# A change to a kernel

A Trainium2 kernel in raw Bass. Each change is traced through the code before it is run; then its result is given, and at the end why.

## The inputs

From the reference program:

~~~python
kernel_name = 'mk_xattn_ffn_d1_seqx_r8_4426e5'
~~~

The reference program's inputs, by name, type and shape:

~~~text
x: float32 [64, 128, 128]
ctx_1024: float32 [64, 120, 128]
mask_BxS2_bf0: bool [64, 120]
L0_xattn_Wq: float32 [128, 128]
L0_xattn_bq: float32 [128]
L0_xattn_Wk: float32 [128, 128]
L0_xattn_bk: float32 [128]
L0_xattn_Wv: float32 [128, 128]
L0_xattn_bv: float32 [128]
L0_xattn_Wo: float32 [128, 128]
L0_xattn_bo: float32 [128]
L0_ffn_Wr: float32 [8, 128]
L0_ffn_W1: float32 [8, 128, 512]
L0_ffn_b1: float32 [8, 512]
L0_ffn_W2: float32 [8, 512, 128]
L0_ffn_b2: float32 [8, 128]
~~~

## The kernel

This version passes the check below. Parts that the changes do not touch are left out, as marked.

~~~python
from contextlib import ExitStack
import concourse.bass as bass
from concourse import mybir
F32 = mybir.dt.float32
F32R = mybir.dt.float32r
U32 = mybir.dt.uint32
I32 = mybir.dt.int32
BF16 = mybir.dt.bfloat16
ALU = mybir.AluOpType
ACT = mybir.ActivationFunctionType
AX = mybir.AxisListType
P = 128
MASKED = -float(2**100)
EPS = 1e-5
class At:
    def __init__(self, pair, parity):
        self.pair, self.parity = pair, parity
    def __add__(self, k):
        n = self.parity + k
        return At(self.pair + n // 2 if n // 2 else self.pair, n % 2)
    def count(self, each, more=0):
        return self.pair * (2 * each) + (self.parity * each + more)
    def uses(self, each, more=0):
        return self.pair * each + (each + more)
def moe_attention(nc, x, ctx, mask, Wq, bq, Wk, bk, Wv, bv, Wo, bo, Wr, W1, b1, W2, b2, out):
    B, S, D = x.shape
    KL = ctx.shape[1]
    E, _, HID = W1.shape
    H, DH = 16, 8
    G, J = 4, 4
    R = 32
    HI2, MHI, MLO, MSK = 16, 24, 25, 26
    NCH = B // 2
    HC = HID // P
    TB = 512
    NTOK = B * S
    TN = TB // P
# ... lines 38 to 40 left out
    ROW = D + 4
# ... lines 42 to 44 left out
    N2 = 2 * S
    K2 = 2 * KL
    KW = 256
    with ExitStack() as st:
        sb = lambda name, shape, dt=F32: st.enter_context(nc.sbuf_tensor(name, shape, dt))
        sem = lambda name: st.enter_context(nc.semaphore(name))
        two = lambda name: [sem(f"{name}{k}") for k in range(2)]
        xres = sb("xres", [P, B, D])
# ... lines 53 to 55 left out
        rows = [sb(f"rows{k}", [P, 2, 2, ROW]) for k in range(2)]
        xcT = [sb(f"xcT{k}", [P, N2 + KW]) for k in range(2)]
# ... lines 58 to 65 left out
        vs = [v[0:KL] for v in vs_all]
# ... lines 67 to 75 left out
        wq3 = [sb(f"wq{k}", [P, G, J, R], F32R) for k in ("hi", "lo")]
        wk3 = [sb(f"wk{k}", [P, G, J, R], F32R) for k in ("hi", "lo")]
        wst = ots[1][:].rearrange("p g (j r) -> p g j r", j=J)
        wraw = sb("wraw", [P, 4, D])
        brow = sb("brow", [3, 2, D])
        bst = [p[0:3].rearrange("p g (j r) -> p g j r", j=J) for p in pt_all]
        augw = part[0][0:3, :].rearrange("p (g j r) -> p g j r", g=G, j=J)
        aug = [sb(f"aug{k}", [3, G, J, R], F32R) for k in "qk"]
        augx = [sb(f"augx{k}", [3, KW], F32R) for k in range(2)]
        ones2 = sb("ones2", [2, N2], F32R)
        masku = sb("masku", [B, KL], mask.dtype)
        maskf = sb("maskf", [B, KL], F32R)
        keep = sb("keep", [3, 1])
        rowsel = [sb(f"rowsel{k}", [P, 1]) for k in "qk"]
        bvb = sb("bvb", [P, 2, D])
        bob = sb("bob", [P, D])
        ident = sb("ident", [P, P])
        wrT = sb("wrT", [P, E])
        wrraw = sb("wrraw", [E, D])
        stats = sb("stats", [P, 4, 6])
        mv = sb("mv", [P, 4, 2])
# ... lines 97 to 100 left out
        yy = sb("yy", [P, 4])
        vyy = sb("vyy", [P, 4])
        top = sb("top", [P, 2, 8])
        topd = sb("topd", [P, 2, 8])
        tope = sb("tope", [P, 2, 8])
# ... lines 106 to 112 stand in the diff
        taken2 = sb("taken2", [P, E], BF16)
        before = sb("before", [P, E], BF16)
        tri = sb("tri", [P, P], BF16)
        trif = sb("trif", [P, P])
        ones = sb("ones", [P, P], BF16)
# ... lines 118 to 124 left out
        zrows = sb("zrows", [P, TN, ROW])
# ... lines 126 to 139 left out
        bsb = sb("bsb", [P, E, HC + 1])
        wsp = sb("wsp", [P, 2, 2, HID], F32R)
        hid = sb("hid", [P, 2, HID])
        braw = hid[0:E * (HC + 1), 0, 0:P]
        b1tile = [sb(f"b1tile{k}", [P, HC]) for k in range(2)]
# ... lines 145 to 150 stand in the diff
        xTh, xTl = ([kflat[k][:, 4 * HID + i * TB:4 * HID + (i + 1) * TB] for k in range(2)] for i in range(2))
        hhl = flat(qb[0], "p b g j q").rearrange("p (k c t) -> p k c t", k=2, c=HC)
        xrow = [rows[k][:].rearrange("p a b w -> p (a b) w") for k in range(2)]
        yT = flat(ots[0], "p g q")
        yrow = [vs_all[0][:, k].rearrange("p h r -> p (h r)").rearrange("p (n d) -> p n d", n=TN) for k in range(2)]
        NY = 4
        wflat = flat(wsp, "p k w n").bitcast(F32).rearrange("p (k b d) -> p k b d", k=NY, b=TN)
        yin = [pt_all, [wflat[:, k] for k in range(NY)]]
        bank = [st.enter_context(nc.psum_tensor(f"bank{k}", [P, 512], F32)) for k in range(8)]
        wide = bank[0:3]
        scores = bank[3:5]
        heads = bank[5]
        small = bank[6:8]
        ysum = (bank[5], bank[7])
        w_in, w_in2 = sem("w_in"), sem("w_in2")
        x_in, ctx_in = two("x_in"), two("ctx_in")
        mask_in, mask_f, mask_dram = sem("mask_in"), sem("mask_f"), sem("mask_dram")
        mask_row = two("mask_row")
        ident_done, pool_done = sem("ident_done"), sem("pool_done")
        prep = sem("prep")
        wr_T, prep2 = sem("wr_T"), sem("prep2")
        lnx_done, ln2_done, ln_chain, dve_chain = sem("lnx_done"), sem("ln2_done"), sem("ln_chain"), sem("dve_chain")
        tx_full, tx_taken, hi_done, hl_done, xbo_done = (sem(k) for k in ("tx_full", "tx_taken", "hi_done", "hl_done", "xbo_done"))
# ... lines 174 to 182 left out
        pos_full, pos_taken, pos_chain, pos_done, hot_done, kept = (
            sem(k) for k in ("pos_full", "pos_taken", "pos_chain", "pos_done", "hot_done", "kept"))
# ... lines 185 to 189 left out
        xt_full, xt_hi, xt_lo, id_done, idn_done = (sem(k) for k in ("xt_full", "xt_hi", "xt_lo", "id_done", "idn_done"))
        h_full, h_hi, h_val, h_lo = sem("h_full"), sem("h_hi"), sem("h_val"), sem("h_lo")
        yt_full, yt_taken, yr_full, yr_taken = sem("yt_full"), sem("yt_taken"), sem("yr_full"), sem("yr_taken")
        y_in, fin_a, fin_b = [sem(f"y_in{k}") for k in range(4)], sem("fin_a"), sem("fin_b")
        xd = nc.dram_tensor("xd", (SPARE + TB, ROW), F32, kind="Internal").ap()
        yd = nc.dram_tensor("yd", (2 * NTOK, D), F32, kind="Internal").ap()
        wd = nc.dram_tensor("wd", (E, P, 4 * HID), F32R, kind="Internal").ap()
# ... lines 197 to 203 stand in the diff
                body(At(pair, 1), None)
            for s in range(NCH - 4, NCH + 2):
                body(At(s // 2, s % 2), s)
        def tiles(eng, body):
            for t in range(-1, 4):
                body(At(t // 2, t % 2), t)
            with eng.Fori(2, NT // 2 - 1) as pair:
                body(At(pair, 0), None)
                body(At(pair, 1), None)
            for t in range(2 * (NT // 2 - 1), NT + 1):
                body(At(t // 2, t % 2), t)
        WSLOTS = {n: e for e, n in enumerate((0, 1, *range(NCH - 4, NCH + 2)))}
        def alone(eng, semaphore, value):
            if not isinstance(value, int):
                value = eng.to_reg(value)
                eng.wait_ge(ident_done, 2)
            eng.wait_ge(semaphore, value)
        def has(n, ahead):
            return n is None or 0 <= n + ahead < NT
        def third(n, ahead):
            return n is None or n + ahead >= 2
        def exists(s, back):
            return s is None or 0 <= s + back < NCH
# ... lines 227 to 232 stand in the diff
                sp.dma_start(brow[:, k, :], b.rearrange("(a n) -> a n", a=1).to_broadcast([3, D])).then_inc(w_in, 16)
            sp.dma_start(wrraw[:, :], Wr).then_inc(w_in, 16)
            sp.dma_start(masku[:, :], mask).then_inc(mask_in, 16)
            sp.dma_start(braw[0:E * HC, :], b1.rearrange("e (c p) -> (e c) p", p=P)).then_inc(b_in, 16)
            sp.dma_start(braw[E * HC:E * HC + E, :], b2).then_inc(b_in, 16)
# ... lines 238 to 251 stand in the diff
            sp.wait_ge(mask_dram, 16)
            sp.wait_ge(zrow_done, 2)
            sp.dma_start(xd[SPARE:SPARE + TB, :].rearrange("(p n) w -> p n w", p=P), zrows[:, :, :]).then_inc(spare_done, 16)
            def slot(s, n):
                if n in WSLOTS:
                    e = WSLOTS[n]
                    if e >= 1:
                        sp.wait_ge(wsplit, 2 * e)
                    sp.dma_start(hid[:, 0, :], W1[e]).then_inc(wraw_in, 16)
                    sp.dma_start(hid[:, 1, :].rearrange("p (c n) -> p c n", c=HC),
                                 W2[e].rearrange("(c p) n -> p c n", p=P)).then_inc(wraw_in, 16)
                if exists(n, 2):
                    c = s + 2
                    if n is None or n >= 0:
                        sp.wait_ge(w_full, s.count(12, 4))
                    if n is not None and n < 0:
                        sp.wait_ge(prep, 1)
                    sp.dma_start(augx[c.parity][2:3, 0:K2].bitcast(F32).rearrange("a (b k) -> a b k", b=2),
                                 maskd.bitcast(F32)[bass.ds(c.count(2), 2), :].rearrange("(a b) k -> a b k", a=1)).then_inc(mask_row[c.parity], 16)
                if exists(n, 4):
                    if exists(n, 2):
                        sp.wait_ge(lnx_done, s.count(1, 3))
                    load_x(s + 4)
                if exists(n, 3) and (n is None or n >= -1):
                    sp.wait_ge(tx_full, s.count(1, 2))
                    load_ctx(s + 3)
                if exists(n, 1):
                    c = s + 1
                    for ready, dense, blocks, done in ((2, ks, kb, kblk), (4, qs, qb, qblk)):
                        sp.wait_ge(w_free, c.count(12, ready))
                        if n is not None and n < 1:
                            sp.wait_ge(pool_done, 4)
                        for j in range(J):
                            src, dst = (x[c.parity][R * j:R * j + R] for x in (dense, blocks))
                            if blocks is qb:
                                src, dst = src.rearrange("p b g q -> p (b g) q"), dst.rearrange("p b g j q -> p (b g) j q")
                            sp.dma_start(dst[:, :, j, :].bitcast(F32), src.bitcast(F32)).then_inc(done[c.parity], 16)
                    sp.wait_ge(nm_split, c.count(2, 2))
                    sp.wait_ge(qblk[c.parity], c.uses(64))
                    for half in range(2):
                        row = MHI + half
                        sp.dma_start(qb[c.parity][row:row + 1].rearrange("a b g j q -> a (b g j) q").bitcast(F32),
                                     negm[c.parity][:, half, :].bitcast(F32)).then_inc(mrow[c.parity], 16)
                if n in WSLOTS:
                    sp.wait_ge(wsplit, 2 * (WSLOTS[n] + 1))
                    sp.dma_start(wd[WSLOTS[n]].bitcast(F32), wsp[:].rearrange("p k w n -> p (k w n)").bitcast(F32)).then_inc(wsave, 16)
            slots(sp, slot)
            sp.wait_ge(tables, 1)
            for e in range(E):
                row = sp.value_load(tab_t[0:1, e:e + 1], min_val=0, max_val=SPARE - TB)
                sp.dma_start(xd[bass.ds(row, TB), :].rearrange("(p n) w -> p n w", p=P), zrows[:, :, :]).then_inc(tail_done, 16)
# ... lines 303 to 309 left out
            def step(t, n):
                ahead = range(0, 4) if n == -1 else (3,)
                for d in ahead:
                    if has(n, d - 1):
                        em = expert(t + (d - 1))
                    if has(n, d):
# ... lines 316 to 321 left out
                        sp.dma_start(xrow[f.parity][:, :, :],
                                     xd[bass.ds(row, TB), :].rearrange("(p n) w -> p n w", p=P)).then_inc(x_tile[f.parity], 16)
                        if third(n, d):
                            sp.wait_ge(h_full, f.count(HC, -HC))
                        sp.dma_start(wtile[f.parity][:, :, 0, :].bitcast(F32),
                                     wd.bitcast(F32)[bass.ds(e, 1)].rearrange("a p (k w n) -> (a p) k w n", k=2, w=2)[:, :, 0, :]).then_inc(w1_tile[f.parity], 16)
                    if has(n, d - 1):
# ... lines 329 to 331 left out
                        sp.dma_start(wtile[m.parity][:, :, 1, :].bitcast(F32),
                                     wd.bitcast(F32)[bass.ds(em, 1)].rearrange("a p (k w n) -> (a p) k w n", k=2, w=2)[:, :, 1, :]).then_inc(w2_tile[m.parity], 16)
                    if has(n, d):
                        if third(n, d):
                            sp.wait_ge(h_val, f.count(HC, -HC))
                        sp.dma_start(b1tile[f.parity][:, :], bsb[:, bass.ds(e, 1), 0:HC].rearrange("p a c -> p (a c)")).then_inc(w1_tile[f.parity], 16)
                    if has(n, d - 1):
                        if third(n, d - 1):
                            sp.wait_ge(yt_taken, m.count(1, -1))
                        sp.dma_start(b2tile[m.parity][:, :], bsb[:, bass.ds(em, 1), HC:HC + 1].rearrange("p a c -> p (a c)")).then_inc(w2_tile[m.parity], 16)
# ... lines 342 to 345 left out
            def load_y(k, q):
                for i in range(2):
                    sp.dma_start(yin[i][k][:, :, :],
                                 yd[bass.ds(q * TB + i * NTOK, TB), :].rearrange("(b t) d -> t b d", t=P)).then_inc(y_in[k], 16)
# ... lines 350 to 356 left out
        def _(pool):
            g = nc.gpsimd
            g.memset(ident[:, :], 0.0).then_inc(ident_done, 1)
            pool.wait_ge(ident_done, 1)
            g.affine_select(out=ident[:, :], in_=ident[:, :], compare_op=ALU.not_equal, fill=1.0, base=0,
                            pattern=[[-1, P]], channel_multiplier=1).then_inc(ident_done, 1)
# ... lines 363 to 365 left out
            g.memset(trif[:, :], 1.0).then_inc(kept, 1)
            pool.wait_ge(kept, 1)
            g.affine_select(out=trif[:, :], in_=trif[:, :], compare_op=ALU.is_gt, fill=0.0, base=0,
                            pattern=[[1, P]], channel_multiplier=-1).then_inc(kept, 1)
            g.memset(zrows[:, :, :], 0.0).then_inc(zrow_done, 1)
            pool.wait_ge(zrow_done, 1)
            g.memset(zrows[:, :, D:D + 1].bitcast(I32), NOWHERE).then_inc(zrow_done, 1)
            for k in range(2):
                g.memset(rows[k][:, :, :, D:ROW], 0.0).then_inc(kept, 1)
            g.iota(eidx[:, :], [[1, E]], base=0, channel_multiplier=0, allow_small_or_imprecise_dtypes=True).then_inc(kept, 1)
            g.iota(region[:, :], [[REGION, E]], base=0, channel_multiplier=0, allow_small_or_imprecise_dtypes=True).then_inc(kept, 1)
            g.iota(idf[:, :], [[S, 2], [NTOK, 2]], base=0, channel_multiplier=1, allow_small_or_imprecise_dtypes=True).then_inc(kept, 1)
            g.iota(thr[:], [[0, E], [TB, NTOK // TB]], base=0, channel_multiplier=0, allow_small_or_imprecise_dtypes=True).then_inc(kept, 1)
            g.iota(tix[:], [[1, NT], [0, E]], base=0, channel_multiplier=0, allow_small_or_imprecise_dtypes=True).then_inc(kept, 1)
            pool.wait_ge(kept, 9)
            def slot(s, n):
                if n in WSLOTS:
                    e = WSLOTS[n]
                    pool.wait_ge(wraw_in, 32 * (e + 1))
                    if e >= 1:
                        pool.wait_ge(wsave, 16 * e)
                    g.tensor_scalar(wsp[:, 0], hid[:], 1.0, 0.0, ALU.mult, ALU.add).then_inc(wsplit, 1)
                    pool.wait_ge(wsplit, 2 * e + 1)
                    g.tensor_tensor(wsp[:, 1], hid[:], wsp[:, 0], ALU.subtract).then_inc(wsplit, 1)
                if exists(n, 2):
                    c = s + 2
                    if n == -2:
                        pool.wait_ge(w_in2, 48)
                    alone(pool, lnx_done, c.count(1, 1))
                    for b in range(2):
                        xb = xres[:, bass.ds(c.count(2, b), 1), :]
                        last = g.tensor_tensor(xb, xb, bob[:, :].rearrange("p (a d) -> p a d", a=1), ALU.add)
                    last.then_inc(xbo_done, 1)
                if exists(n, 2):
                    k = c.parity
                    pool.wait_ge(tx_taken, c.count(1, 1))
                    if n is None or n >= 0:
                        alone(pool, w_full, s.count(12, 4))
                    g.tensor_scalar(xcTh[k][:, :], xcT[k][:, :], 1.0, 0.0, ALU.mult, ALU.add).then_inc(hi_done, 1)
                    alone(pool, hi_done, c.count(1, 1))
                    g.tensor_tensor(xcTl[k][:, :], xcT[k][:, :], xcTh[k][:, :], ALU.subtract).then_inc(hl_done, 1)
                if exists(n, -1):
                    r = s + -1
                    alone(pool, ln2_done, r.count(1, 1))
                    rw = rows[r.parity]
                    g.tensor_scalar(rw[:, :, 1, 0:D], rw[:, :, 0, 0:D], 1.0, 0.0, ALU.mult, ALU.add).then_inc(rows2, 1)
                    g.tensor_scalar(rw[:, :, :, D:D + 1].bitcast(I32).rearrange("p b k a -> p (b k a)"), idf[:, :], 1.0, 0.0, ALU.mult, ALU.add).then_inc(rows2, 1)
                    alone(pool, rows2, r.count(3, 2))
                    g.tensor_scalar(idf[:, :], idf[:, :], 1.0, float(N2), ALU.mult, ALU.add).then_inc(rows2, 1)
                    alone(pool, rows2, r.count(3, 3))
                if exists(n, -2):
                    r = s + -2
                    alone(pool, pos_done, r.count(1, 1))
                    for bk in range(4):
                        g.indirect_dma_start(xd, bass.IndirectOffsetOnAxis(ap=posi[r.parity][:, bk:bk + 1], axis=0),
                                             rows[r.parity][:, bk // 2, bk % 2, :], None,
                                             bounds_check=SPARE - 1, oob_is_err=False).then_inc(scat[r.parity], 16)
            slots(pool, slot)
            def keep_places(t, n, d):
                f = t + d
# ... lines 426 to 431 stand in the diff
                    keep_places(t, n, 1)
                if has(n, -1):
                    p = t + -1
                    k = p.parity
# ... lines 436 to 441 stand in the diff
                if has(n, -1):
                    alone(pool, idn_done, p.count(1, 1))
                    alone(pool, yr_taken, p.count(1, 1))
                    for j in range(TN):
                        g.indirect_dma_start(yd, bass.IndirectOffsetOnAxis(ap=idn[k][:, j:j + 1], axis=0), yrow[k][:, j, :], None,
# ... lines 447 to 449 left out
        def _(dve):
            v = nc.vector
            chain = [0]
            def link(ins):
                chain[0] += 1
                ins.then_inc(dve_chain, 1)
                dve.wait_ge(dve_chain, chain[0])
# ... lines 457 to 510 stand in the diff
                dve.wait_ge(ott_full, s.count(2, k + 1))
                if not first:
                    dve.wait_ge(on_done, s.count(2, k))
                v.reciprocal(rden[:].rearrange("p g j -> p (g j)"), src[:, :, DH]).then_inc(rc_done, 1)
                dve.wait_ge(rc_done, s.count(2, k + 1))
                if not first:
                    dve.wait_ge(ont_full, s.count(2, k))
                v.tensor_tensor(on[:], src[:, :, 0:DH],
                                rden[:].rearrange("p g (j a) -> p (g j) a", a=1).to_broadcast([P, H, DH]),
                                ALU.mult).then_inc(on_done, 1)
            def residual(m):
# ... lines 522 to 524 left out
                xb = xres[:, bass.ds(s.count(2, k), 1), :].rearrange("p a d -> p (a d)")
                v.tensor_tensor(xb, small[1][:, 0:D], xb, ALU.add).then_inc(x1_done, 1)
            def slot(s, n):
# ... lines 528 to 533 left out
                def unsplit(u):
# ... lines 535 to 542 left out
                    v.tensor_tensor(*views, ALU.subtract).then_inc(w_free, 1)
                def add_values():
                    dve.wait_ge(v_full, c.count(1, 1))
                    v.tensor_tensor(vs[k][:, :, :, 0:DH].rearrange("p b h d -> p (b h) d"),
                                    small[0][0:KL, 0:2 * D].rearrange("p (b h d) -> p (b h) d", b=2, h=H),
                                    bvb[0:KL].rearrange("p b (h d) -> p (b h) d", h=H), ALU.add).then_inc(v_taken, 1)
                def best(u):
                    b, gg = divmod(u, G)
                    dve.wait_ge(w_full, c.count(12, 5 + u))
                    v.tensor_reduce(mx[:, b, gg, :], wide[(4 + u) % 3][:, 0:J * KL].rearrange("p (j k) -> p j k", j=J),
                                    op=ALU.max, axis=AX.X).then_inc(w_free, 1)
# ... lines 554 to 571 left out
                def route(k):
# ... lines 573 to 577 left out
                    elif k == 1:
                        dve.wait_ge(top_exp, r.count(1, 1))
                        v.tensor_reduce(tsum[:, :], tope[:], op=ALU.add, axis=AX.X).then_inc(top_chain, 1)
# ... lines 581 to 583 left out
                    elif k == 3:
                        if exists(n, -3):
                            dve.wait_ge(pos_done, r.count(1))
                        for b in range(2):
                            last = v.tensor_tensor(hot[:, b], pick[:, 2 * b:2 * b + 2].rearrange("p (k a) -> p k a", a=1).to_broadcast([P, 2, E]),
                                                   eidx[:].rearrange("p (a e) -> p a e", a=1).to_broadcast([P, 2, E]), ALU.is_equal)
# ... lines 590 to 596 stand in the diff
                            dve.wait_ge(pos_chain, r.count(3))
                        v.tensor_tensor(taken[:], hot[:, :, 0, :], hot[:, :, 1, :], ALU.add).then_inc(top_chain, 1)
                    else:
                        dve.wait_ge(top_chain, r.count(6, 5))
                        v.tensor_tensor(taken2[:, :], taken[:, 0, :], taken[:, 1, :], ALU.add).then_inc(top_chain, 1)
                def position(k):
                    if not exists(n, -2):
                        return
                    if k == 0:
                        dve.wait_ge(pos_full, r.count(1, 1))
                        v.tensor_tensor(place[:], small[1][:, 16:16 + 2 * E].rearrange("p (b e) -> p b e", b=2),
                                        region[:].rearrange("p (a e) -> p a e", a=1).to_broadcast([P, 2, E]), ALU.add).then_inc(pos_taken, 1)
                        v.tensor_tensor(before[:, :], before[:, :], taken2[:, :], ALU.add).then_inc(pos_chain, 1)
# ... lines 610 to 615 left out
                    elif k == 2:
                        dve.wait_ge(pos_chain, r.count(3, 2))
                        v.tensor_reduce(posf[:, :], placed[:], op=ALU.add, axis=AX.X).then_inc(pos_chain, 1)
# ... lines 619 to 660 left out
                if exists(n, 3):
                    f = s + 3
                    dve.wait_ge(x_in[f.parity], f.uses(16))
# ... lines 664 to 683 left out
                if todo:
                    dve.wait_ge(ln_chain, (s + 3).count(LN, 2))
                    v.tensor_scalar(ve[:, :], mv[:, :, 1], EPS, None, ALU.add).then_inc(ln_chain, 1)
# ... lines 687 to 713 left out
                if exists(n, 1):
                    dve.wait_ge(nm_full, c.count(1, 1))
                    nsrc = small[0][0:J * G * 2, 0:S]
                    v.tensor_scalar(negm[k][:, 0, :], nsrc, -1.0, None, ALU.mult).then_inc(nm_split, 1)
                    dve.wait_ge(nm_split, c.count(2, 1))
                    v.scalar_tensor_tensor(negm[k][:, 1, :], nsrc, -1.0, negm[k][:, 0, :], ALU.mult, ALU.subtract).then_inc(nm_split, 1)
                if exists(n, -1):
                    alone(dve, rl_full, s.count(1))
                    lg = small[1][:, 0:2 * E].rearrange("p (b e) -> p b e", b=2)
                    if n != 1:
                        alone(dve, routed, s.count(1, -1))
                    for b in range(2):
                        last = v.max(top[:, b, :], lg[:, b, :])
                    last.then_inc(top_max, 1)
                    alone(dve, top_max, s.count(1))
                    for b in range(2):
# ... lines 730 to 735 stand in the diff
            link(v.tensor_tensor(over[:], cnt[:].rearrange("a (e j) -> a e j", j=1).to_broadcast([1, E, NTOK // TB]), thr[:], ALU.is_gt))
            link(v.tensor_reduce(cum[0][:, :], over[:], op=ALU.add, axis=AX.X))
            for k, step in enumerate((1, 2, 4)):
                old, new = cum[k], cum[k + 1]
                link(v.tensor_copy(new[:, 0:step], old[:, 0:step]))
                link(v.tensor_tensor(new[:, step:E], old[:, step:E], old[:, 0:E - step], ALU.add))
            link(v.tensor_tensor(past[:], tix[:], cum[3][:].rearrange("a (j e) -> a j e", j=1).to_broadcast([1, NT, E]), ALU.is_ge))
            link(v.tensor_reduce(tile_e[:, :], past[:], op=ALU.add, axis=AX.X))
            link(v.tensor_tensor(pastn[:], past[:], cum[0][:].rearrange("a (j e) -> a j e", j=1).to_broadcast([1, NT, E]), ALU.mult))
            link(v.tensor_reduce(tile_s[:, :], pastn[:], op=ALU.add, axis=AX.X))
            link(v.tensor_tensor(tile_r[0][:, :], tix[:, :, 0], tile_s[:, :], ALU.subtract))
            link(v.tensor_scalar(tile_r[1][:, :], tile_e[:, :], float(REGION), None, ALU.mult))
            link(v.scalar_tensor_tensor(tile_r[2][:, :], tile_r[0][:, :], float(TB), tile_r[1][:, :], ALU.mult, ALU.add))
            link(v.tensor_scalar(tab_r[:, :], tile_r[2][:, :], float(SPARE), None, ALU.min))
            link(v.tensor_scalar(tab_e[:, :], tile_e[:, :], float(E - 1), None, ALU.min))
            v.tensor_tensor(tab_t[:, :], cnt[:, :], region[0:1, :], ALU.add).then_inc(tables, 1)
            def lower(t, c):
                dve.wait_ge(h_val, t.count(HC, c + 1))
                v.tensor_tensor(hhl[:, 1, c, :], hid[:, c % 2, :], hhl[:, 0, c, :], ALU.subtract).then_inc(h_lo, 1)
            def lower_x(t):
                dve.wait_ge(xt_hi, t.count(1, 1))
                v.tensor_tensor(xTl[t.parity], bank[4][:, :], xTh[t.parity], ALU.subtract).then_inc(xt_lo, 1)
            def step(t, n):
                if n == -1:
                    lower_x(t + 1)
                for c in range(HC):
                    if has(n, 1):
                        lower(t + 1, c)
                    if c == 1 and has(n, 2):
                        lower_x(t + 2)
                    if c == 2 and has(n, -1):
                        p = t + -1
# ... lines 768 to 774 stand in the diff
                        dve.wait_ge(yr_full, t.count(1))
                    v.tensor_scalar(yT[:, :], ysum[t.parity][:, :], b2tile[t.parity][:, 0:1], None, ALU.add).then_inc(yt_taken, 1)
            tiles(dve, step)
            def combine(k, it):
                q = it * NY + k
                dve.wait_ge(y_in[k], it * 32 + 32)
# ... lines 781 to 792 stand in the diff
        @block.scalar
        def _(act):
            a = nc.scalar
            def halve(c, u, n):
                if n == -1 and u == 0:
                    act.wait_ge(prep, 1)
# ... lines 799 to 801 left out
                width, used = ((KW, K2), (N2, N2))[u // 2]
                dst, src = (w[:, 0:2 * width].rearrange("p (g n) -> p g n", g=2)[:, :, 0:used] for w in (part[u % 2], wide[u % 3]))
                a.activation(dst, src, ACT.Identity, scale=rowsel[1 - u // 2][:, 0:1]).then_inc(w_part, 1)
            def slot(s, n):
                c = s + 1
                if exists(n, 1):
                    halve(c, 0, n)
                    halve(c, 1, n)
                if exists(n, -1):
                    take_on(s, -1)
                for t in range(8):
                    if exists(n, 0):
                        act.wait_ge(b_full, s.count(8, t + 1))
                        if t >= NP:
                            act.wait_ge(pv_done, s.count(8, t - NP + 1))
                        elif n != 0:
                            act.wait_ge(pv_done, s.count(8, t - NP + 1))
                        a.activation(pt[t % NP][:].rearrange("p j q -> p (j q)"), scores[t % 2][0:KL, :], ACT.Exp,
                                     scale=SCALE).then_inc(exp_done, 1)
                    if t in (1, 2) and exists(n, 1):
                        halve(c, t + 1, n)
                    if t == 4 and exists(n, 0):
                        take_heads(s, 0, n)
                    if t == 2 and exists(n, 2):
                        f = s + 2
                        act.wait_ge(tx_full, f.count(1, 1))
                        if n is None or n >= 0:
                            act.wait_ge(hl_done, s.count(1, 1))
                            act.wait_ge(v_full, s.count(1, 1))
                        a.activation(xcT[f.parity][:, 0:N2 + K2], small[1][:, 0:N2 + K2], ACT.Copy).then_inc(tx_taken, 1)
                    if t == 6 and exists(n, 0):
                        take_on(s, 0)
                    if t == 6 and exists(n, -1):
                        act.wait_ge(x2t_full, s.count(1))
                        if n != 1:
                            act.wait_ge(rl_full, s.count(1, -1))
                        a.activation(x2s[:, :], small[0][:, 0:N2], ACT.Copy).then_inc(x2t_taken, 1)
                if exists(n, 0):
                    take_heads(s, 1, n)
                if exists(n, -1):
                    act.wait_ge(top_sub, s.count(1))
                    a.activation(tope[:].rearrange("p b e -> p (b e)"), topd[:].rearrange("p b e -> p (b e)"), ACT.Exp).then_inc(top_exp, 1)
# ... lines 844 to 848 left out
            def take_on(s, k):
# ... lines 850 to 854 left out
                a.activation(onT[:, :], small[1][:, 0:S], ACT.Copy).then_inc(ont_taken, 1)
            slots(act, slot)
            def upper_x(t, n, d):
                f = t + d
                act.wait_ge(xt_full, f.count(1, 1))
                if third(n, d):
                    act.wait_ge(h_full, f.count(HC, -HC))
                a.activation(xTh[f.parity], bank[4][:, :], ACT.Copy).then_inc(xt_hi, 1)
            def step(t, n):
# ... lines 864 to 866 left out
                for c in range(HC):
                    if has(n, 1):
# ... lines 869 to 871 left out
                        act.wait_ge(h_full, f.count(HC, c + 1))
                        a.activation(hhl[:, 0, c, :], bank[c][:, :], ACT.Gelu, bias=bias).then_inc(h_hi, 1)
                        if c >= 2 or n != -1:
                            act.wait_ge(h_lo, f.count(HC, c - 1))
                        a.activation(hid[:, c % 2, :], bank[c][:, :], ACT.Gelu, bias=bias).then_inc(h_val, 1)
# ... lines 877 to 879 left out
            with act.Fori(0, NQ) as q:
                act.wait_ge(fin_b, q + 1)
                act.dma_start(out[bass.ds(q * TN, TN), :, :].rearrange("b s d -> s b d"),
                              xres[:, bass.ds(q * TN, TN), :]).then_inc(out_done, 16)
            act.wait_ge(out_done, 16 * NQ)
        @block.tensor
        def _(pe):
            t_ = nc.tensor
            pe.wait_ge(ident_done, 2)
            pe.wait_ge(w_in, 7 * 16)
            pe.wait_ge(b_in, 32)
# ... lines 891 to 901 stand in the diff
                    pe.wait_ge(w_free, 1)
                if u == 0:
                    pe.wait_ge(hl_done, c.count(1, 1))
                    pe.wait_ge(mask_row[k], c.uses(16))
                for gg in range(2):
                    g = 2 * (u % 2) + gg
                    dst = wide[u % 3][:, gg * width:(gg + 1) * width]
                    hi, lo = (w[:, g].rearrange("p j r -> p (j r)") for w in halves)
# ... lines 910 to 912 left out
                    if u < 2:
                        last = t_.matmul(dst, am[0:3, g].rearrange("p j r -> p (j r)"), augx[k][0:3, :], start=False, stop=True)
                    else:
                        last = t_.matmul(dst, am[0:2, g].rearrange("p j r -> p (j r)"), ones2[0:2, :], start=False, stop=True)
# ... lines 917 to 931 left out
            def turn_on(s, k):
                pe.wait_ge(on_done, s.count(2, k + 1))
                t_.transpose(small[1][:, 0:S], on[:].rearrange("p h d -> p (h d)"), ident[:, :]).then_inc(ont_full, 1)
            def project_out(s, k):
                pe.wait_ge(ont_taken, s.count(2, k + 1))
                t_.matmul(small[1][:, 0:D], onT[:, :], wraw[:, 3, :], start=True, stop=True).then_inc(wo_full, 1)
# ... lines 938 to 961 left out
            def slot(s, n):
# ... lines 963 to 982 left out
                for t in range(8):
# ... lines 984 to 1042 left out
                    if exists(n, 1) and t == 7:
# ... lines 1044 to 1050 left out
                        t_.transpose(small[0][0:J * G * 2, 0:S], mx[:].rearrange("p b g j -> p (b g j)"), ident[:, :]).then_inc(nm_full, 1)
# ... lines 1052 to 1064 left out
            t_.matmul(small[0][:, 0:E], ones[:, :], before[:, :], start=True, stop=True).then_inc(cnt_full, 1)
# ... lines 1066 to 1073 left out
            def step(t, n):
# ... lines 1075 to 1077 left out
                for c in range(HC):
                    cs = slice(c * P, (c + 1) * P)
                    if has(n, 0):
# ... lines 1081 to 1085 left out
                        pe.wait_ge(h_hi, t.count(HC, c + 1))
                        t_.matmul(y[:, :], w[:, 0, 1, cs], hhl[:, 0, c, :], start=c == 0, stop=False)
                        t_.matmul(y[:, :], w[:, 1, 1, cs], hhl[:, 0, c, :], start=False, stop=False)
                        pe.wait_ge(h_lo, t.count(HC, c + 1))
# ... lines 1090 to 1092 left out
                    if has(n, 1):
# ... lines 1094 to 1098 left out
                        if n != -1:
                            pe.wait_ge(h_val, t.count(HC, c + 1))
                        t_.matmul(bank[c][:, :], w[:, 0, 0, cs], xh, start=True, stop=False)
                        t_.matmul(bank[c][:, :], w[:, 0, 0, cs], xl, start=False, stop=False)
                        t_.matmul(bank[c][:, :], w[:, 1, 0, cs], xh, start=False, stop=True).then_inc(h_full, 1)
                    if c == 1 and has(n, 2):
                        turn_x(t, n, 2)
                    if c == 2 and has(n, -1):
# ... lines 1107 to 1110 left out
                        else:
                            pe.wait_ge(yr_taken, p.count(1))
# ... lines 1113 to 1133 left out
~~~

## The check

Each version is built for the chip and then run in the instruction-level simulator with its race detector on. The run must end, and the outputs must be finite and agree with the reference within bounds. A version can fail by a data race, a semaphore race, a deadlock, NaN or inf, wrong values, a read of memory that it has not written, or a refusal by the build. The simulator fills memory that was never written with NaN and refuses most reads of bytes that still belong to an earlier tile.

## Change 1, to the kernel above

~~~diff
--- before.py
+++ after.py
@@ -106,7 +106,6 @@
         tsum = sb("tsum", [P, 2])
         tinv = sb("tinv", [P, 2])
         tidx = sb("tidx", [P, 2, 8], U32)
-        prob = sb("prob", [P, B, 2])
         pick = sb("pick", [P, 4])
         hot = sb("hot", [P, 2, 2, E], BF16)
         taken = sb("taken", [P, 2, E], BF16)
@@ -145,6 +144,8 @@
         b2tile = [sb(f"b2tile{k}", [P, 1]) for k in range(2)]
         idt = [sb(f"idt{k}", [P, TN], I32) for k in range(2)]
         idn = [sb(f"idn{k}", [P, TN], I32) for k in range(2)]
+        sht = [sb(f"sht{k}", [P, TN]) for k in range(2)]
+        shn = [sb(f"shn{k}", [P, TN]) for k in range(2)]
         flat = lambda t, spec: t[:].rearrange(f"{spec} -> p ({spec[2:]})")
         kflat = [flat(kb[k], "p g j n") for k in range(2)]
         wtile = [kflat[k][:, 0:4 * HID].rearrange("p (k w n) -> p k w n", k=2, w=2) for k in range(2)]
@@ -197,7 +198,7 @@
         maskd = nc.dram_tensor("maskd", (B, KL), F32R, kind="Internal").ap()
         out_done = sem("out_done")
         def slots(eng, body):
-            for s in range(-3, 4):
+            for s in range(-2, 4):
                 body(At(s // 2, s % 2), s)
             with eng.Fori(2, NCH // 2 - 2) as pair:
                 body(At(pair, 0), None)
@@ -227,6 +228,10 @@
         block = st.enter_context(nc.Block())
         @block.sync
         def _(sp):
+            def load_x(c):
+                sp.dma_start(xres[:, bass.ds(c.count(2), 2), :],
+                             x[bass.ds(c.count(2), 2), :, :].rearrange("b s d -> s b d")).then_inc(x_in[c.parity], 16)
+            load_x(At(0, 0))
             for k, w in enumerate((Wq, Wk, Wv, Wo)):
                 sp.dma_start(wraw[:, k, :], w).then_inc(w_in, 16)
             for k, b in enumerate((bq, bk)):
@@ -238,14 +243,11 @@
             for b in range(2):
                 sp.dma_start(bvb[:, b, :], bv.rearrange("(a n) -> a n", a=1).to_broadcast([P, D])).then_inc(w_in2, 16)
             sp.dma_start(bob[:, :], bo.rearrange("(a n) -> a n", a=1).to_broadcast([P, D])).then_inc(w_in2, 16)
-            def load_x(c):
-                sp.dma_start(xres[:, bass.ds(c.count(2), 2), :],
-                             x[bass.ds(c.count(2), 2), :, :].rearrange("b s d -> s b d")).then_inc(x_in[c.parity], 16)
             def load_ctx(c):
                 sp.dma_start(ctxin[c.parity][:, :, :],
                              ctx[bass.ds(c.count(2), 2), :, :].rearrange("b s d -> s b d")).then_inc(ctx_in[c.parity], 16)
-            load_x(At(0, 0))
             load_ctx(At(0, 0))
+            load_x(At(0, 1))
             load_ctx(At(0, 1))
             sp.wait_ge(mask_f, 1)
             sp.dma_start(maskd.bitcast(F32), maskf[:, :].bitcast(F32)).then_inc(mask_dram, 16)
@@ -426,6 +428,7 @@
                 alone(pool, x_tile[f.parity], f.uses(16))
                 if third(n, d):
                     alone(pool, idn_done, f.count(1, -1))
+                g.tensor_copy(sht[f.parity][:, :], xrow[f.parity][:, :, D + 1])
                 g.tensor_copy(idt[f.parity][:, :], xrow[f.parity][:, :, D:D + 1].bitcast(I32).rearrange("p n a -> p (n a)")).then_inc(id_done, 1)
             def step(t, n):
                 if n == -1:
@@ -436,6 +439,7 @@
                     alone(pool, id_done, p.count(1, 1))
                     if third(n, -1):
                         alone(pool, y_out[k], p.uses(64, -64))
+                    g.tensor_copy(shn[k][:, :], sht[k][:, :])
                     g.tensor_copy(idn[k][:, :], idt[k][:, :]).then_inc(idn_done, 1)
                 if has(n, 1) and n != -1:
                     keep_places(t, n, 1)
@@ -457,54 +461,6 @@
             def put(ins):
                 chain[0] += 1
                 ins.then_inc(dve_chain, 1)
-            put(v.memset(wst[:], 0.0))
-            for k in range(4):
-                put(v.memset(bst[k][:], 0.0))
-            put(v.memset(mv[:], 1.0))
-            put(v.memset(stats[:], 1.0))
-            put(v.memset(ones2[:].bitcast(F32), 1.0))
-            for k in range(2):
-                put(v.memset(augx[k][:].bitcast(F32), 1.0))
-                put(v.memset(xcT[k][:, N2 + K2:N2 + KW], 0.0))
-                link(v.memset(vs[k][:], 0.0))
-                put(v.memset(vs[k][:, :, :, DH:DH + 1], 1.0))
-            put(v.memset(bst[2][:, :, :, MSK:MSK + 1], MASKED))
-            put(v.memset(bst[0][:, :, :, MSK:MSK + 1], 1.0))
-            put(v.memset(bst[1][:, :, :, MHI:MLO + 1], 1.0))
-            dve.wait_ge(mask_in, 16)
-            v.tensor_copy(maskf[:, :], masku[:, :]).then_inc(mask_f, 1)
-            dve.wait_ge(ident_done, 2)
-            idv = ident[:, :].rearrange("p (j r) -> p j r", j=J)
-            for k, r0 in ((0, 16), (1, 8)):
-                put(v.tensor_reduce(rowsel[k][:, :], idv[:, :, r0:r0 + 8], op=ALU.add, axis=AX.XY))
-            dve.wait_ge(w_in, 7 * 16)
-            link(v.tensor_scalar(keep[:, :], ident[0:3, 2:3], -1.0, 1.0, ALU.mult, ALU.add))
-            for k in range(2):
-                bsrc = brow[:, k, :].rearrange("a (g j d) -> a (g j) d", g=G, j=J)
-                for c in range(3):
-                    link(v.tensor_copy(bst[k][:].rearrange("a g j r -> a (g j) r")[:, :, 8 * c:8 * c + 8], bsrc))
-            for k in range(2):
-                link(v.tensor_scalar(bst[k][:], bst[k][:], keep[:, 0:1], None, ALU.mult))
-                if k == 1:
-                    link(v.scalar_tensor_tensor(bst[3][:], bst[2][:], ident[0:3, 2:3], bst[1][:], ALU.mult, ALU.add))
-                src = bst[3] if k == 1 else bst[0]
-                link(v.tensor_scalar(augw[:], src[:], ident[0:3, 1:2], None, ALU.mult))
-                link(v.tensor_tensor(aug[k][:], src[:], augw[:], ALU.subtract))
-            for raw, halves in ((1, wk3), (0, wq3)):
-                wsrc = wraw[:, raw, :].rearrange("p (h d) -> p h d", h=H)
-                for c in range(3):
-                    link(v.tensor_copy(wst[:].rearrange("p g j r -> p (g j) r")[:, :, 8 * c:8 * c + 8], wsrc))
-                link(v.tensor_copy(halves[0][:], wst[:]))
-                link(v.tensor_tensor(halves[1][:], wst[:], halves[0][:], ALU.subtract))
-            dve.wait_ge(wr_T, 2)
-            link(v.tensor_copy(bsb[:, :, 0:HC], small[0][:, E:E + E * HC].rearrange("p (e c) -> p e c", e=E)))
-            link(v.tensor_copy(bsb[:, :, HC:HC + 1], small[0][:, E + E * HC:2 * E + E * HC].rearrange("p (e a) -> p e a", a=1)))
-            v.tensor_copy(wrT[:, :], small[0][:, 0:E]).then_inc(prep, 1)
-            dve.wait_ge(w_in2, 48)
-            dve.wait_ge(kept, 9)
-            link(v.tensor_copy(tri[:, :], trif[:, :]))
-            link(v.memset(ones[:, :], 1.0))
-            link(v.memset(before[:, :], 0.0))
             def normalise(m, first):
                 s, k = m
                 src = small[0][:, :].rearrange("p (h r) -> p h r", h=H)
@@ -590,7 +546,7 @@
                         last.then_inc(top_chain, 1)
                     elif k == 4:
                         dve.wait_ge(top_chain, r.count(6, 4))
-                        v.tensor_tensor(prob[:, bass.ds(r.count(2), 2), :], tope[:, :, 0:2],
+                        v.tensor_tensor(rows[r.parity][:, :, :, D + 1], tope[:, :, 0:2],
                                         tinv[:].rearrange("p (b a) -> p b a", a=1).to_broadcast([P, 2, 2]),
                                         ALU.mult).then_inc(routed, 1)
                         if exists(n, -3):
@@ -730,6 +686,56 @@
                         last = v.max_index(tidx[:, b, :], top[:, b, :], lg[:, b, :])
                     last.then_inc(rl_taken, 1)
                     v.tensor_tensor(topd[:], top[:], top[:, :, 0:1].to_broadcast([P, 2, E]), ALU.subtract).then_inc(top_sub, 1)
+            put(v.memset(mv[:], 1.0))
+            link(v.memset(stats[:], 1.0))
+            dve.wait_ge(ident_done, 2)
+            slot(At(-2, 1), -3)
+            put(v.memset(wst[:], 0.0))
+            for k in range(4):
+                put(v.memset(bst[k][:], 0.0))
+            put(v.memset(ones2[:].bitcast(F32), 1.0))
+            for k in range(2):
+                put(v.memset(augx[k][:].bitcast(F32), 1.0))
+                put(v.memset(xcT[k][:, N2 + K2:N2 + KW], 0.0))
+                link(v.memset(vs[k][:], 0.0))
+                put(v.memset(vs[k][:, :, :, DH:DH + 1], 1.0))
+            put(v.memset(bst[2][:, :, :, MSK:MSK + 1], MASKED))
+            put(v.memset(bst[0][:, :, :, MSK:MSK + 1], 1.0))
+            put(v.memset(bst[1][:, :, :, MHI:MLO + 1], 1.0))
+            dve.wait_ge(mask_in, 16)
+            v.tensor_copy(maskf[:, :], masku[:, :]).then_inc(mask_f, 1)
+            dve.wait_ge(ident_done, 2)
+            idv = ident[:, :].rearrange("p (j r) -> p j r", j=J)
+            for k, r0 in ((0, 16), (1, 8)):
+                put(v.tensor_reduce(rowsel[k][:, :], idv[:, :, r0:r0 + 8], op=ALU.add, axis=AX.XY))
+            dve.wait_ge(w_in, 7 * 16)
+            link(v.tensor_scalar(keep[:, :], ident[0:3, 2:3], -1.0, 1.0, ALU.mult, ALU.add))
+            for k in range(2):
+                bsrc = brow[:, k, :].rearrange("a (g j d) -> a (g j) d", g=G, j=J)
+                for c in range(3):
+                    link(v.tensor_copy(bst[k][:].rearrange("a g j r -> a (g j) r")[:, :, 8 * c:8 * c + 8], bsrc))
+            for k in range(2):
+                link(v.tensor_scalar(bst[k][:], bst[k][:], keep[:, 0:1], None, ALU.mult))
+                if k == 1:
+                    link(v.scalar_tensor_tensor(bst[3][:], bst[2][:], ident[0:3, 2:3], bst[1][:], ALU.mult, ALU.add))
+                src = bst[3] if k == 1 else bst[0]
+                link(v.tensor_scalar(augw[:], src[:], ident[0:3, 1:2], None, ALU.mult))
+                link(v.tensor_tensor(aug[k][:], src[:], augw[:], ALU.subtract))
+            for raw, halves in ((1, wk3), (0, wq3)):
+                wsrc = wraw[:, raw, :].rearrange("p (h d) -> p h d", h=H)
+                for c in range(3):
+                    link(v.tensor_copy(wst[:].rearrange("p g j r -> p (g j) r")[:, :, 8 * c:8 * c + 8], wsrc))
+                link(v.tensor_copy(halves[0][:], wst[:]))
+                link(v.tensor_tensor(halves[1][:], wst[:], halves[0][:], ALU.subtract))
+            dve.wait_ge(wr_T, 2)
+            link(v.tensor_copy(bsb[:, :, 0:HC], small[0][:, E:E + E * HC].rearrange("p (e c) -> p e c", e=E)))
+            link(v.tensor_copy(bsb[:, :, HC:HC + 1], small[0][:, E + E * HC:2 * E + E * HC].rearrange("p (e a) -> p e a", a=1)))
+            v.tensor_copy(wrT[:, :], small[0][:, 0:E]).then_inc(prep, 1)
+            dve.wait_ge(w_in2, 48)
+            dve.wait_ge(kept, 9)
+            link(v.tensor_copy(tri[:, :], trif[:, :]))
+            link(v.memset(ones[:, :], 1.0))
+            link(v.memset(before[:, :], 0.0))
             slots(dve, slot)
             dve.wait_ge(cnt_full, 1)
             link(v.tensor_copy(cnt[:, :], small[0][0:1, 0:E]))
@@ -768,7 +774,9 @@
                         dve.wait_ge(yr_full, p.count(1, 1))
                         if third(n, -1):
                             dve.wait_ge(y_out[p.parity], p.uses(64, -64))
-                        v.tensor_copy(yrow[p.parity][:].rearrange("p n d -> p (n d)"), bank[6][:, :]).then_inc(yr_taken, 1)
+                        dve.wait_ge(idn_done, p.count(1, 1))
+                        v.tensor_tensor(yrow[p.parity][:], bank[6][:, :].rearrange("p (n d) -> p n d", n=TN),
+                                        shn[p.parity][:].rearrange("p (n a) -> p n a", a=1).to_broadcast([P, TN, D]), ALU.mult).then_inc(yr_taken, 1)
                 if has(n, 0):
                     dve.wait_ge(yt_full, t.count(1, 1))
                     if has(n, -1):
@@ -781,12 +789,8 @@
                 for i, done in enumerate((fin_a, fin_b)):
                     if i:
                         dve.wait_ge(fin_a, q + 1)
-                    for b in range(TN):
-                        xb = xres[:, bass.ds(q * TN + b, 1), :].rearrange("p a d -> p (a d)")
-                        last = v.scalar_tensor_tensor(xb, yin[i][k][:, b, :],
-                                                      prob[:, bass.ds(q * TN + b, 1), i:i + 1].rearrange("p a k -> p (a k)"),
-                                                      xb, ALU.mult, ALU.add)
-                    last.then_inc(done, 1)
+                    xb = xres[:, bass.ds(q * TN, TN), :]
+                    v.tensor_tensor(xb, yin[i][k][:, :, :], xb, ALU.add).then_inc(done, 1)
             with dve.Fori(0, NQ // NY) as it:
                 for k in range(NY):
                     combine(k, it)
@@ -891,11 +895,12 @@
             t_.transpose(small[0][:, 0:E], wrraw[:, :], ident[0:E, 0:E]).then_inc(wr_T, 1)
             nb = E * (HC + 1)
             t_.transpose(small[0][:, E:E + nb], braw[:, :], ident[0:nb, 0:nb]).then_inc(wr_T, 1)
-            pe.wait_ge(prep, 1)
             def project(c, u, n):
                 k = c.parity
                 halves, cols, am = (((wk3, slice(N2, N2 + KW), aug[1]), (wq3, slice(0, N2), aug[0]))[u // 2])
                 width = (KW, N2)[u // 2]
+                if n == -1 and u == 0:
+                    pe.wait_ge(prep, 1)
                 if n != -1:
                     pe.wait_ge(w_free, c.count(12, u - 2))
                 elif u == 3:
~~~

### Trace

1. The hunks, in the diff's order.
 - `prob` (SBUF) is removed.
 - `sht`, `shn` ([P, TN], two of each) are added.
 - `slots` starts at s = -2 instead of -3.
 - `load_x` is defined earlier. `load_x(At(0, 0))` goes first on the sync queue, and `load_x(At(0, 1))` is issued between the two context loads.
 - Pool copies column D+1 of `xrow` to `sht`, then `sht` to `shn`.
 - The DVE set-up block moves after the definition of `slot`. Ahead of it now stand the `mv`/`stats` memsets, a wait on `ident_done`, and `slot(At(-2, 1), -3)`.
 - `route(4)` writes the probability into `rows[r.parity][:, :, :, D + 1]`.
 - The `yrow` copy becomes a multiply by `shn`, after a wait on `idn_done`.
 - In `combine`, each of the two passes becomes one `tensor_tensor` add.
 - PE's `pe.wait_ge(prep, 1)` moves from before all slots into `project`, at n == -1 and u == 0.

2. Dropping slot -3 on every engine. In that slot s = At(-2, 1). On sync, `exists(n, 4)` holds (chunk 1), `exists(n, 2)` fails and `n >= -1` fails, so it only ran `load_x(At(0, 1))`. That load now stands in the prologue. On Pool, the printed conditions reach at most n+2 = -1, so nothing ran. ACT's printed conditions also reach only n+2. DVE's `exists(n, 3)` gives chunk 0, and the explicit call replaces it. No `x_in` count is lost: 16 per chunk, by parity. This closes for the printed lines.

3. DVE chain counts. `put` and `link` both add one to `chain[0]` and to `dve_chain`. `mv` makes 1; the linked `stats` makes 2 and waits for 2, so both are written before the layer norm of slot -3 reads them. Later values follow from the same Python counter, so the move keeps them consistent.

4. The shares carried in the rows. Pool sets `rows[k][:, :, :, D:ROW]` to zero before `kept` reaches 9. DVE writes column D+1 in `route(4)`, after its own `dve.wait_ge(kept, 9)`. Pool's scatter waits `pos_done`, which DVE raises a slot later than `routed`. `zrows` puts 0.0 in column D+1 of the tail rows, so those reads are finite. All operands are SBUF, legal for both engines.

5. `sht` and `shn`. For tile 0 the `sht` copy precedes the `idt` copy on Pool's queue, and `id_done` follows the second. The `shn` copy runs after `id_done`, and `idn_done` reaches p+1 after it. DVE waits `idn_done` p+1 before reading `shn`. Can tile 2 overwrite `shn[0]` under DVE's read for tile 0? Pool waits `yr_taken` 1 in tile 0's step before its scatter, so that read is over. `sht[0]` for tile 2 is written after `idn_done` 2, past tile 0's copy. The multiply has one PSUM input (`bank[6]`) and one SBUF input, within the Trainium skill's limit of one PSUM tensor input (PSUM page). There is no cycle either, since Pool raises `idn_done` before it waits on `yr_taken`.

6. `combine` with the scaled `yin`: y_in 32, fin_a, fin_b keep their counts. `xb` is [P, TN, D] and `yin[i][k]` is [P, TN, D]. This holds.

7. The moved `prep` wait. Before, PE did nothing in the slots until DVE had raised `prep`, after all the memsets. Which accesses leaned on it? First `small[0]`: DVE reads it for `bsb` and `wrT` before `prep`. In slot -2 PE has chunk 0's transposes, which ACT takes from `small[1][:, 0:N2 + K2]`, another bank. Project u = 0 in slot -1 waits `prep`. PE's full order inside slot -1 is left out, so this point is not settled further.

8. Second, `xcT`. DVE writes its padding with `put(v.memset(xcT[k][:, N2 + K2:N2 + KW], 0.0))`, now after slot -3. ACT writes only `xcT[f.parity][:, 0:N2 + K2]`. Pool then reads the whole tile: `g.tensor_scalar(xcTh[k][:, :], xcT[k][:, :], 1.0, 0.0, ...)`, width N2 + KW. KW is 256 and K2 is 2·KL; the memset exists because K2 is below KW.

9. Does anything order DVE's memset of `xcT[0]` before Pool's read in slot -2? Pool's waits there are `kept` 9, `w_in2` 48, `lnx_done` 1, `tx_taken` 1.
 - `lnx_done` 1 comes from DVE's slot -3, which stands ahead of the memsets in the new order.
 - `tx_taken` 1 is ACT's, after `tx_full` 1. At n = -2 the `hl_done` and `v_full` waits are skipped.
 - `tx_full` 1 is PE's, after `ident_done`, `w_in`, `b_in`, the normalised x and the context.
 - `w_in2` and `ctx_in` for chunk 0 come from DMAs issued before `sp.wait_ge(mask_f, 1)`, so DVE's `mask_f` is not behind them either.
 - `alone(pool, w_full, ...)` is skipped for n < 0.

10. In the old code one chain was memset, `prep`, PE's slots, `tx_full`, ACT, `tx_taken`, Pool; `lnx_done` 1, then raised behind the whole set-up block, gave the order too. The diff cuts its `prep` link: in the new order the first `prep` wait on PE and on ACT is at n == -1. The memset of `xcT[0]` and Pool's slot -2 read are then unordered. In time DVE probably writes first: a handful of memsets against PE's transposes, an ACT copy and Pool's adds into `xres`. So the values may well be zeros, but no semaphore carries the order.

11. The PE lines of slot -2 are left out; they could hold a wait on semaphores that DVE raises, and no printed semaphore is raised between the `xcT` memset and `mask_f`/`prep`.

12. Weighing: the share path (steps 4 to 6) holds. The fault is the padding of `xcT[0]`, written by DVE and read by Pool with nothing between them. An unwritten read (NaN) would need DVE to be late; the missing order holds on every schedule. The forecast is a data race.

Verdict before the run: it fails with a data race (chance of passing: 14 in 100).

### Result

The version failed with a data race.

~~~text
RaceCondition: Single-core race (core 0)
READ(xcT0) without proper synchronization with prior op WRITE(xcT0) which is DVE instruction #29, but this READ is only synchronized with DVE instructions through #21.
Prior Instruction I-1946 : DVE Memset out=[dt.float32@xcT0_set+496:[[512, 128], [1, 16]]] mode=Const constant=0  update:S[dve_chain]++1
Current Instruction I-1264 :  PL TensorScalarPtr wait:S[tx_taken]>=1 out=[dt.float32r@xcTh0_set:[[512, 128], [1, 512]]] in=[dt.float32@xcT0_set:[[512, 128], [1, 512]], 1, 0] op0=AluOpType.mult reverse0=False op1=AluOpType.add reverse1=False apply_transpose=False is_tensor_scalar_addr=False is_scalar_tensor_tensor=False is_tensor_tensor_scan=False negate_second_output=False  update:S[hi_done]++1
~~~

## Trying a fix

Steps 9 and 10 found it. Memset I-1946, DVE #29, writes `xcT0` from element 496, 16 wide; Pool's I-1264 reads all 512. `lnx_done` covers DVE only through #21: `wst`, four `bst`, `ones2` and `augx[0]` are #22 to #28. The padding must precede the early slot.

~~~diff
--- before.py
+++ after.py
@@ -688,4 +688,6 @@
                     v.tensor_tensor(topd[:], top[:], top[:, :, 0:1].to_broadcast([P, 2, E]), ALU.subtract).then_inc(top_sub, 1)
             put(v.memset(mv[:], 1.0))
+            for k in range(2):
+                put(v.memset(xcT[k][:, N2 + K2:N2 + KW], 0.0))
             link(v.memset(stats[:], 1.0))
             dve.wait_ge(ident_done, 2)
@@ -697,5 +699,4 @@
             for k in range(2):
                 put(v.memset(augx[k][:].bitcast(F32), 1.0))
-                put(v.memset(xcT[k][:, N2 + K2:N2 + KW], 0.0))
                 link(v.memset(vs[k][:], 0.0))
                 put(v.memset(vs[k][:, :, :, DH:DH + 1], 1.0))
~~~

The linked `stats` memset now waits for `dve_chain` 4, so both paddings are written before slot -3 raises `lnx_done`, for which Pool waits before it reads either tile. The chain total is unchanged and no buffer or wait is added, so no new cycle arises. The risk is a second race that this one hid: the moved `prep` wait also guarded `small[0]`, and PE's left-out lines in slots -2 and -1 might use it early. Chance of passing: 84 in 100.

The patched version passed the check.

The run confirms that the missing padding order was the fault, and that the left-out PE lines raise no second fault over `small[0]` in this check; the patched version was not run on a chip. The patch cures the fault and keeps the whole change. Only `xcT[0]` needed the move. Pool first reads `xcT[1]` in slot -1, after `lnx_done` 2, which by the printed conditions DVE raises in its slot -2, behind the whole set-up block.

## Why change 1 failed

Engines meet only through semaphores, as the Trainium skill's architecture page says, so a buffer set up on one engine needs an increment, raised after its write, that the reader on another engine waits for, directly or through a chain. Before the change, PE passed `prep` ahead of all its slots, and `tx_full` and `tx_taken` carried that order to Pool; `lnx_done` 1, raised behind the set-up block, carried it too.

By the code a chip would lack this order too. The memset comes early, so the bytes are likely zero in time; a late one would feed stale columns into `xcTh`.

The trace in hindsight. Steps 8 to 10 decided it: the padding memset, Pool's full-width read, `lnx_done` 1 now raised ahead of that memset, and the lost `prep` link.

Step 11 is false: "no printed semaphore is raised between the `xcT` memset and `mask_f`/`prep`". The `put` and `link` calls there raise `dve_chain`, as the message prints for the memset itself. No printed line of another engine waits on `dve_chain`, so the conclusion stands.

Step 5 has a wrong count. For tile 2, `alone(pool, idn_done, f.count(1, -1))` waits for 1, not 2, and `idn_done` 2 comes only in the next step. Tile 0's copies precede `idn_done` 1, so its conclusion stands.

Step 4 is wrong that `pos_done` comes a slot later than `routed`. `route` for chunk s - 2 follows the `top_sub` that ends slot s - 1, and slot s waits for its `routed`; `position`, guarded by `exists(n, -2)`, handles the same chunk in that same slot. The patched version keeps these lines.

Step 7 is wrong that `prep` came after all the memsets: those of `ones` and `before` follow it in the old code too. The padding memset does precede it, so the lost link is as told.

Steps 2, 7 and 11 rested partly on left-out lines of PE and others. The first result settles step 11's doubt for this pair: no left-out PE wait carried the order. Step 7's doubt about `small[0]` is answered by the patched version, which keeps the moved `prep` wait and passes.

To carry over. When a set-up wait is moved later, or work is hoisted ahead of a set-up block, list each buffer that block initialises, padding columns included, and find for each first access from another engine a semaphore raised after that write, for which the access waits directly or through a chain.
